# A change to a kernel

A Trainium2 kernel in raw Bass. Each change is traced through the code before it is run; then its result is given, and at the end why.

## The inputs

From the reference program:

~~~python
kernel_name = 'mk_gnn_ffn_d1_gnn_r8_7f80a8'
~~~

The reference program's inputs, by name, type and shape:

~~~text
x: float32 [6250, 256]
src: int32 [200000]
dst: int32 [200000]
edge_type_16: int32 [200000]
edge_weight1: float32 [200000, 1]
L0_gnn_weight: float32 [16, 256, 256]
L0_gnn_gate_weight: float32 [16, 256, 1]
L0_ffn_gate_w: float32 [256, 8]
L0_ffn_gate_b: float32 [8]
L0_ffn_w1: float32 [8, 256, 1024]
L0_ffn_b1: float32 [8, 1024]
L0_ffn_w2: float32 [8, 1024, 256]
L0_ffn_b2: float32 [8, 256]
~~~

## The kernel

This version passes the check below. Parts that the changes do not touch are left out, as marked.

~~~python
import concourse.bass as bass
from concourse import mybir
from contextlib import ExitStack
FP32 = mybir.dt.float32
INT32 = mybir.dt.int32
ALU = mybir.AluOpType
ACT = mybir.ActivationFunctionType
AX = mybir.AxisListType
P = 128
BANKS = 8
BANK = 512
EPS = 1e-5
FLOAT_MAX = 3.4028234663852886e38
NAN_AS, POSINF_AS, NEGINF_AS = 0.0, 10000.0, -10000.0
# ... lines 15 to 20 stand in the diff
class Shapes:
    def __init__(s, x, src, weight, w1, gate_w):
        s.N, s.D = x.shape
        s.E, = src.shape
        s.R = weight.shape[0]
        s.X = gate_w.shape[1]
        s.F = w1.shape[2]
        s.KD = s.D // P
        s.KF = s.F // P
        s.NT = cdiv(s.N, P)
        s.last = s.N - (s.NT - 1) * P
        s.T = cdiv(s.E, P)
        s.T_run = cdiv(s.T, RING) * RING
        s.EC = cdiv(s.T_run, P)
        s.T_pad = s.EC * P
        s.CAP = max(1, -(-5 * s.N // (4 * s.X)))
        s.ST = cdiv(s.CAP, P)
        s.SLOTS = s.X * s.CAP
def build(nc, x, src, dst, rel, norm, weight, gate_weight, gate_w, gate_b, w1, b1, w2, b2, out):
    s = Shapes(x, src, weight, w1, gate_w)
    N, D, R, X, F, KD, KF, NT, T = s.N, s.D, s.R, s.X, s.F, s.KD, s.KF, s.NT, s.T
    CAP, ST = s.CAP, s.ST
    with ExitStack() as ctx:
        def sb(name, shape, dt=FP32):
            return ctx.enter_context(nc.sbuf_tensor(name, shape, dt))
        def sem(name):
            return ctx.enter_context(nc.semaphore(name))
        def dram(name, shape, dt=FP32):
            return nc.dram_tensor(name, shape, dt).ap()
        m = {
            "node_table": dram("node_table", [N, D + R]),
            "message": dram("message_table", [N * R, D]),
            "span_scratch": dram("span_scratch", [6, s.T_pad]),
            "buf": dram("expert_buf", [s.SLOTS, D]),
            "ybuf": dram("expert_out", [s.SLOTS, D]),
        }
        m["x"] = sb("rows", [P, NT, D])
        m["ident"] = sb("ident", [P, P])
        m["iota"] = sb("iota", [P, P])
        m["tri"] = sb("tri", [P, P])
        m["ones"] = sb("ones", [P, P])
        m["mv"] = sb("mean_var", [P, NT, 2])
# ... lines 63 to 67 left out
        m["bank"] = [ctx.enter_context(nc.psum_tensor(f"bank{i}", [P, BANK], FP32)) for i in range(BANKS)]
# ... lines 69 to 74 left out
        with ExitStack() as graph:
# ... lines 76 to 83 left out
            m["steer_dve"] = gsb("steer_dve", [1, s.T_run // GROUP, 3], INT32)
            m["steer_pe"] = gsb("steer_pe", [1, s.T_run // GROUP], INT32)
            m["block_base"] = gsb("block_base", [P, NT])
            m["rel_steps"] = gsb("rel_steps", [P, R])
            m["W"] = gsb("W", [P, KD, R, D])
            prepare(nc, s, m, x, src, dst, rel, norm, weight, gate_weight)
            banded(nc, s, m)
            tables(nc, s, m, gate_weight)
            edges(nc, s, m)
        routing(nc, s, m, x, gate_w, gate_b)
        experts(nc, s, m, w1, b1, w2, b2)
        combine(nc, s, m, out)
def only_if(nc, m, e, wanted, program):
    flag = nc.values_load(m["banded"][0:1, 0:1], engines=[e.engine], min_val=0, max_val=1)
    with e.If(flag == wanted):
        program(e)
    with e.Else():
        e.nop()
def prepare(nc, s, m, x, src, dst, rel, norm, weight, gate_weight):
    N, D, R, KD, NT, T, EC = s.N, s.D, s.R, s.KD, s.NT, s.T, s.EC
    CHUNK = 7
    NCH = cdiv(NT, CHUNK)
    GROUPS = s.T_run // GROUP
    spans = [(c * CHUNK, min((c + 1) * CHUNK, NT)) for c in range(NCH)]
    with ExitStack() as ctx:
        def sb(name, shape, dt=FP32):
            return ctx.enter_context(nc.sbuf_tensor(name, shape, dt))
        def sem(name):
            return ctx.enter_context(nc.semaphore(name))
        GW_rows = sb("GW_rows", [R, D])
        GW = sb("GW", [P, KD, R])
        NODES = 3
        node = [sb(f"node_rows{i}", [P, CHUNK, D + R]) for i in range(NODES)]
        stats = sb("stats", [P, NT, 6])
        TILE_ROWS = 6
        area = sb("edge_area", [P, TILE_ROWS, s.T_pad])
        src_f, dst_f, rel_f, norm_f = (area[:, k, :].rearrange("p (j e) -> p j e", e=P) for k in range(4))
        raw = {"src": src_f.bitcast(INT32), "dst": dst_f.bitcast(INT32), "rel": rel_f.bitcast(INT32), "norm": norm_f}
        MN, B0, B1, BASE, OFF, BAD = range(TILE_ROWS)
        q = sb("tile_facts", [P, TILE_ROWS, EC])
        mx = sb("tile_max", [P, EC])
        t1 = sb("tile_t1", [P, EC])
# ... lines 126 to 132 stand in the diff
        pT, pG, pE = bank[0:2], bank[2:4], bank[4:6]
        x_loaded = m["x_loaded"]
        x_padded = sem("x_padded")
        gw_loaded = sem("gw_loaded")
        gw_in_psum = sem("gw_in_psum")
        gw_ready = sem("gw_ready")
        edges_padded = sem("edges_padded")
        edges_loaded = sem("edges_loaded")
        consts_ready = sem("consts_ready")
        consts_step = sem("consts_step")
        dve_step = sem("dve_step")
        var_ready = sem("var_ready")
        std_ready = sem("std_ready")
        h_ready = sem("h_ready")
        hT_in_psum = sem("hT_in_psum")
        hT_ready = sem("hT_ready")
        gates_in_psum = sem("gates_in_psum")
        gates_ready = sem("gates_ready")
        nodes_stored = [sem(f"nodes_stored{c}") for c in range(NCH)]
        facts_ready = sem("facts_ready")
        facts_stored = sem("facts_stored")
        facts_loaded = sem("facts_loaded")
        cols_ready = sem("cols_ready")
        colT_in_psum = sem("colT_in_psum")
        colT_copied = sem("colT_copied")
        base_in_psum = sem("base_in_psum")
        base_used = sem("base_used")
        def stores_of(c):
            a, b = spans[c]
            return 32 if b == NT and b - a > 1 else 16
        full_tiles = s.E // P
        head = P * (EC - 1)
        EDGE_DMAS = 48 if s.E % P else 32
        NBANKS = cdiv(EC, 4)
        def place(ap, j):
            if j < EC - 1:
                return ap[:, 0:head].rearrange("e (p j) -> e j p", j=EC - 1)[:, j, :]
            return ap[:, head:head + P]
        with nc.Block() as block:
            @block.sync
            def _(sp):
                sp.wait_ge(x_padded, 1)
# ... lines 175 to 195 left out
                for k in range(KD):
                    sp.dma_start(m["W"][:, k, :, :],
# ... lines 198 to 235 left out
            def _(dve):
                chain = [0]
                def link(ins):
                    chain[0] += 1
                    ins.then_inc(dve_step, 1)
                    dve.wait_ge(dve_step, chain[0])
# ... lines 242 to 244 left out
                    for i in range(a, b):
                        last = nc.vector.bn_stats(stats[:, i, :], m["x"][:, i, :])
                    link(last)
                    for i in range(a, b):
                        last = nc.vector.bn_aggr(m["mv"][:, i, :], stats[:, i, :])
                    link(last)
                    nc.vector.tensor_scalar(m["nmr"][:, a:b], m["mv"][:, a:b, 1], EPS, None, ALU.add).then_inc(var_ready, 1)
                moments(0)
                for c, (a, b) in enumerate(spans):
                    if c + 1 < NCH:
                        moments(c + 1)
                    dve.wait_ge(std_ready, c + 1)
                    link(nc.vector.reciprocal(m["rstd"][:, a:b], m["nmr"][:, a:b]))
                    if c >= NODES:
                        dve.wait_ge(nodes_stored[c - NODES], stores_of(c - NODES))
                    for i in range(a, b):
                        nc.vector.tensor_scalar(node[c % NODES][:, i - a, 0:D], m["x"][:, i, :], m["mv"][:, i, 0:1], m["rstd"][:, i:i + 1],
                                                ALU.subtract, ALU.mult).then_inc(h_ready, 1)
                dve.wait_ge(edges_loaded, 4 * EDGE_DMAS)
                link(nc.vector.tensor_copy(dst_f, raw["dst"][:, :, :]))
                nc.vector.tensor_copy(src_f, raw["src"][:, :, :])
                nc.vector.tensor_scalar(rel_f, raw["rel"][:, :, :], float(WINDOW), None, ALU.mult).then_inc(cols_ready, 1)
                nc.vector.tensor_reduce(q[:, MN, :], dst_f, AX.X, ALU.min)
                link(nc.vector.tensor_reduce(mx[:, :], dst_f, AX.X, ALU.max))
                nc.vector.tensor_copy(ti[:, 0, :], q[:, MN, :])
                link(nc.vector.tensor_copy(ti[:, 1, :], mx[:, :]))
                link(nc.vector.tensor_scalar(ti[:, :, :], ti[:, :, :], P.bit_length() - 1, None, ALU.arith_shift_right))
                nc.vector.tensor_copy(q[:, B0, :], ti[:, 0, :])
                link(nc.vector.tensor_copy(q[:, B1, :], ti[:, 1, :]))
                link(nc.vector.tensor_scalar(t1[:, :], q[:, B0, :], float(P), float(P - WINDOW), ALU.mult, ALU.add))
                link(nc.vector.tensor_tensor(q[:, BASE, :], q[:, MN, :], t1[:, :], ALU.min))
                link(nc.vector.tensor_tensor(t1[:, :], q[:, BASE, :], t1[:, :], ALU.is_equal))
                link(nc.vector.tensor_tensor(t2[:, :], mx[:, :], q[:, BASE, :], ALU.subtract))
                link(nc.vector.tensor_scalar(t1[:, :], t1[:, :], float(WINDOW), float(WINDOW), ALU.mult, ALU.add))
                nc.vector.tensor_tensor(q[:, BAD, :], t2[:, :], t1[:, :], ALU.is_ge)
                link(nc.vector.tensor_copy(ti[:, 0, :], q[:, BASE, :]))
                link(nc.vector.tensor_scalar(ti[:, 0, :], ti[:, 0, :], 2 * P - 1, None, ALU.bitwise_and))
                nc.vector.tensor_copy(q[:, OFF, :], ti[:, 0, :])
                dve.wait_ge(colT_in_psum, 4 * NBANKS)
                link(nc.vector.tensor_tensor(rel_f[:, :, 0:P - 1], dst_f[:, :, 0:P - 1], dst_f[:, :, 1:P], ALU.is_gt))
                link(nc.vector.tensor_reduce(t2[:, :], rel_f[:, :, 0:P - 1], AX.X, ALU.add))
                nc.vector.tensor_tensor(q[:, BAD, :], q[:, BAD, :], t2[:, :], ALU.add).then_inc(facts_ready, 1)
# ... lines 287 to 293 stand in the diff
                nc.vector.tensor_reduce(G(SUM0), by_group(B0), AX.X, ALU.add)
                link(nc.vector.tensor_reduce(bad[0:1, 0:1], row(BAD), AX.X, ALU.add))
                nc.vector.tensor_copy(m["group_row"][0:1, :, 0], G(FIRST))
                nc.vector.tensor_tensor(G(BEYOND), G(LAST), G(FIRST), ALU.subtract)
                nc.vector.tensor_copy(G(NEW, 0, 1), G(LAST, 0, 1))
                nc.vector.tensor_tensor(G(NEW, 1), G(LAST, 1), G(LAST, 0, GROUPS - 1), ALU.subtract)
                nc.vector.tensor_copy(G(TRIG, 0, 1), G(FIRST, 0, 1))
                nc.vector.tensor_tensor(G(TRIG, 1), G(FIRST, 1), G(FIRST, 0, GROUPS - 1), ALU.subtract)
# ... lines 302 to 308 stand in the diff
                link(nc.vector.tensor_scalar(G(X1), G(X1), 0.0, None, ALU.is_lt))
                link(nc.vector.tensor_reduce(bad[0:1, 2:3], G(X1), AX.X, ALU.add))
                nc.vector.tensor_scalar(m["group_row"][0:1, :, 1], G(BEYOND), 1.0, None, ALU.add)
                nc.vector.tensor_scalar(bad[0:1, 3:4], G(FIRST, GROUPS - 1), float(NT - 1), None, ALU.not_equal)
                link(nc.vector.tensor_tensor(bad[0:1, 1:2], bad[0:1, 1:2], bad[0:1, 2:3], ALU.add))
                link(nc.vector.tensor_tensor(bad[0:1, 0:1], bad[0:1, 0:1], bad[0:1, 1:2], ALU.add))
                link(nc.vector.tensor_tensor(bad[0:1, 0:1], bad[0:1, 0:1], bad[0:1, 3:4], ALU.add))
                link(nc.vector.tensor_tensor(bad[0:1, 0:1], bad[0:1, 0:1], G(FIRST, 0, 1), ALU.add))
                nxt = fact[0:1, BAD, 0:s.T_run - 1]
                link(nc.vector.tensor_tensor(nxt, fact[0:1, MN, 0:s.T_run - 1], fact[0:1, MN, 1:s.T_run], ALU.is_gt))
                link(nc.vector.tensor_reduce(bad[0:1, 2:3], nxt, AX.X, ALU.add))
                link(nc.vector.tensor_tensor(bad[0:1, 0:1], bad[0:1, 0:1], bad[0:1, 2:3], ALU.add))
                nc.vector.tensor_scalar(m["banded"][0:1, :], bad[0:1, 0:1], 0.0, None, ALU.is_equal)
# ... lines 322 to 331 stand in the diff
                for k, parts in enumerate(((off[:, :, 2], off[:, :, 1], off[:, :, 0]), (off[:, :, 5], off[:, :, 4], off[:, :, 3]),
                                           (G(X0), off[:, :, 7], off[:, :, 6]))):
                    link(nc.vector.scalar_tensor_tensor(G(PACK0 + k), parts[0], 256.0, parts[1], ALU.mult, ALU.add))
                    link(nc.vector.scalar_tensor_tensor(G(PACK0 + k), G(PACK0 + k), 256.0, parts[2], ALU.mult, ALU.add))
                    nc.vector.tensor_copy(m["steer_dve"][0:1, :, k], G(PACK0 + k))
                for k, c0 in enumerate(range(0, s.T_pad, BANK)):
                    c1 = min(c0 + BANK, s.T_pad)
                    key = m["key_of"][:, c0:c1]
                    dve.wait_ge(base_in_psum, k + 1)
                    nc.vector.tensor_tensor(key, m["dst_of"][:, c0:c1], pE[k % 2][:, 0:c1 - c0], ALU.subtract).then_inc(base_used, 1)
                    dve.wait_ge(base_used, k + 1)
                tmp = area[:, MN, :]
                link(nc.vector.tensor_scalar(tmp, m["key_of"][:, :], float(WINDOW), -2.0 * P, ALU.is_ge, ALU.mult))
                link(nc.vector.tensor_tensor(m["key_of"][:, :], m["key_of"][:, :], m["rel8_of"][:, :], ALU.add))
                nc.vector.tensor_tensor(m["key_of"][:, :], m["key_of"][:, :], tmp, ALU.add)
            def gates(act, c):
                a, b = spans[c]
                act.wait_ge(gates_in_psum, b)
                nc.scalar.activation(node[c % NODES][:, 0:b - a, D:D + R], pG[c % 2][:, 0:(b - a) * R].rearrange("p (t r) -> p t r", r=R),
                                     ACT.Sigmoid).then_inc(gates_ready, 1)
            @block.scalar
            def _(act):
                act.wait_ge(gw_in_psum, 1)
                nc.scalar.activation(GW[:, :, :].rearrange("p k r -> p (k r)"), pG[0][:, 0:KD * R], ACT.Copy).then_inc(gw_ready, 1)
                for c, (a, b) in enumerate(spans):
                    act.wait_ge(var_ready, c + 1)
                    nc.scalar.activation(m["nmr"][:, a:b], m["nmr"][:, a:b], ACT.Sqrt).then_inc(std_ready, 1)
                    if c:
                        gates(act, c - 1)
                    for i in range(a, b):
                        act.wait_ge(hT_in_psum, i + 1)
                        nc.scalar.activation(hT[i % 2][:, :, :].rearrange("p k n -> p (k n)"), pT[i % 2][:, 0:KD * P],
                                             ACT.Copy).then_inc(hT_ready, 1)
                gates(act, NCH - 1)
                n = 0
                for name in ("dst_of", "rel8_of", "src_of", "norm_of"):
                    for j0 in range(0, EC, 4):
                        act.wait_ge(colT_in_psum, n + 1)
                        for j in range(j0, min(j0 + 4, EC)):
                            last = nc.scalar.activation(place(m[name], j), pE[n % 2][:, (j - j0) * P:(j - j0 + 1) * P], ACT.Copy)
                        last.then_inc(colT_copied, 1)
                        n += 1
# ... lines 374 to 420 left out
def banded(nc, s, m):
    N, D, R, KD, NT = s.N, s.D, s.R, s.KD, s.NT
# ... lines 423 to 426 left out
    with ExitStack() as ctx:
        def sb(name, shape, dt=FP32):
            return ctx.enter_context(nc.sbuf_tensor(name, shape, dt))
# ... lines 430 to 441 left out
        sums = sb("sums", [P, KD, R, 2 * P])
        zero = sb("zero", [P, 1])
# ... lines 444 to 447 left out
        product = m["bank"][5:7]
# ... lines 449 to 452 left out
        select_ready, tile_summed, tile_added = m["select_ready"], m["summed"], m["added"]
# ... lines 454 to 460 left out
        multiplied = sem("b_multiplied")
        block_out = sem("b_block_out")
# ... lines 463 to 465 left out
        def half(k):
            return sums[:, :, :, k * P:(k + 1) * P].rearrange("p k r n -> p (k r) n")
        def steer(e, table, g, width, top):
            ap = table[0:1, bass.ds(g, 1), :].rearrange("o g q -> o (g q)") if width > 1 else table[0:1, bass.ds(g, 1)]
            _, values = nc.values_load_multi_w_load_instructions(ap, engines=[e.engine], min_val=0, max_val=top)
            return values
        with nc.Block() as block:
# ... lines 473 to 480 left out
            def _(pool):
                def program(pool):
                    def gather_round(b, again):
                        for h in range(SETS):
# ... lines 485 to 487 left out
                            pool.sem_inc(wait_passed, 1)
# ... lines 489 to 499 left out
            def _(dve):
                STEPS = 4
                def program(dve):
# ... lines 503 to 508 left out
                    def weigh(g, b, h):
# ... lines 510 to 516 left out
                        nc.vector.tensor_tensor(gate_hot[:, :, :], rel_hot[:, :, :],
                                                gathered[:, h * GROUP:(h + 1) * GROUP, D:D + R], ALU.mult).then_inc(step_done, 1)
# ... lines 519 to 521 left out
                        nc.vector.tensor_tensor(coef[h % 2][:, :], gate[:, :], m["norm_of"][:, bass.ds(g * GROUP, GROUP)],
                                                ALU.mult).then_inc(step_done, 1)
                        dve.wait_ge(step_done, g * STEPS + 4)
                        for t in range(GROUP):
                            nc.vector.tensor_scalar(select[h % 2][t][:, :], m["iota"][:, :], m["key_of"][:, bass.ds(g * GROUP + t, 1)],
                                                    coef[h % 2][:, t:t + 1], ALU.is_equal, ALU.mult).then_inc(select_ready, 1)
                    def add(at, bank_ap):
                        to = sums[:, :, :, bass.ds(at, WINDOW)]
                        return nc.vector.tensor_tensor(to, to, bank_ap.rearrange("p (k r n) -> p k r n", k=KD, r=R), ALU.add)
                    def add_group(g, h):
                        packs = steer(dve, m["steer_dve"], g, 3, 2 ** 24 - 1)
                        def field(k, shift, top, why):
                            v = packs[k] >> shift if shift else packs[k]
                            return nc.s_assert_within(v & top, 0, top, skip_runtime_bounds_check_because=why)
                        new = field(2, 20, 1, "one bit")
                        dve.reg_add(need, need, new)
                        dve.wait_ge(half_clear, dve.snap(need, min_val=1, max_val=NT + 1))
                        for t in range(GROUP):
                            at = nc.s_assert_within(field(t // 3, 8 * (t % 3), 255, "eight bits"), 0, 2 * P - WINDOW,
                                                    skip_runtime_bounds_check_because="a window ends with its block at the latest")
                            dve.wait_ge(tile_summed, g * GROUP + (t // PER_BANK + 1) * PER_BANK)
                            if not (isinstance(g, int) and g == 0 and t == 0):
                                dve.wait_ge(tile_added, g * GROUP + t)
                            add(at, visit[t // PER_BANK][:, t % PER_BANK * KD * KEYS:(t % PER_BANK + 1) * KD * KEYS]).then_inc(tile_added, 1)
                        beyond = field(2, 19, 1, "one bit")
                        with dve.If(beyond == 0):
                            dve.nop()
                        with dve.Else():
                            tile = field(2, 16, GROUP - 1, "three bits")
                            col = g * GROUP + tile
                            block_no = dve.snap(need, min_val=2, max_val=NT)
                            n = dve.snap(lates, min_val=0, max_val=NT)
# ... lines 554 to 557 left out
                            nc.vector.tensor_scalar(late_key[:, 1:2], late_key[:, 0:1], 0.0, 2.0 * P, ALU.min, ALU.mult).then_inc(late_step, 1)
# ... lines 559 to 562 left out
                            nc.vector.tensor_scalar(late_select[:, :], m["iota"][:, :], late_key[:, 0:1],
                                                    coef[h % 2][:, bass.ds(tile, 1)], ALU.is_equal, ALU.mult).then_inc(late_ready, 1)
                            dve.wait_ge(late_summed, n + 1)
                            dve.wait_ge(tile_added, g * GROUP + GROUP)
                            at = nc.s_assert_within(((block_no - 1) & 1) << (P.bit_length() - 1), 0, P,
                                                    skip_runtime_bounds_check_because="the start of a half")
                            add(at, late[:, 0:KD * KEYS]).then_inc(late_added, 1)
                            dve.reg_add(lates, lates, 1)
                            dve.wait_ge(late_added, n + 1)
                            dve.sem_inc(wait_passed, 1)
                        dve.sem_inc(group_done, 1)
                    nc.vector.memset(zero[:, :], 0.0).then_inc(zero_ready, 1)
                    for h in range(SETS):
                        fetch(h, h)
                    weigh(0, 0, 0)
                    def turn(b, h):
                        g = b * SETS + h
                        weigh(g + 1, b + (h + 1) // SETS, (h + 1) % SETS)
                        add_group(g, h)
                    for h in range(SETS):
                        turn(0, h)
                        fetch(SETS + h, h)
                    with dve.Fori(1, ROUNDS - 1) as b:
                        for h in range(SETS):
                            turn(b, h)
                            fetch(b * SETS + SETS + h, h)
                    for h in range(SETS - 1):
                        turn(ROUNDS - 1, h)
                    add_group(ROUNDS * SETS - 1, SETS - 1)
                only_if(nc, m, dve, 1, program)
            @block.scalar
            def _(act):
                def program(act):
                    act.wait_ge(zero_ready, 1)
                    zeros = zero[:, 0:1].rearrange("p (a b) -> p a b", a=1).broadcast_to([P, KD * R, P])
                    for k in range(2):
                        nc.scalar.activation(half(k), zeros, ACT.Copy).then_inc(half_clear, 1)
                    act.sem_inc(block_out, 1)
                    def emit(d, k):
                        act.wait_ge(multiplied, d + 1)
                        nc.scalar.activation(half(k), zeros, ACT.Copy).then_inc(half_clear, 1)
                        nc.scalar.activation(m["x"][:, bass.ds(d, 1), :].rearrange("p a f -> p (a f)"), product[k][:, 0:D],
                                             ACT.Copy).then_inc(block_out, 1)
                    with act.Fori(0, NT // 2) as j:
                        emit(2 * j, 0)
                        emit(2 * j + 1, 1)
                    if NT % 2:
                        emit(NT - 1, 0)
                only_if(nc, m, act, 1, program)
            @block.tensor
            def _(pe):
                def program(pe):
                    blocks = pe.alloc_register("b_blocks")
# ... lines 616 to 630 stand in the diff
                            if t % PER_BANK == 0 and not (isinstance(b, int) and g == 0):
                                pe.wait_ge(tile_added, g * GROUP - GROUP + t + PER_BANK)
                            pe.wait_ge(select_ready, g * GROUP + t + 1)
                            for f in range(KD):
                                last = nc.tensor.matmul(bank[:, c0 + f * KEYS:c0 + (f + 1) * KEYS],
# ... lines 636 to 642 stand in the diff
                            pe.wait_ge(late_ready, n + 1)
                            for f in range(KD):
                                last = nc.tensor.matmul(late[:, f * KEYS:(f + 1) * KEYS], late_rows[:, f * P:(f + 1) * P],
# ... lines 646 to 666 stand in the diff
                    with pe.Fori(1, ROUNDS) as b:
                        for h in range(SETS):
                            sum_group(b, h)
# ... lines 670 to 676 stand in the diff
    PAIR = BANK // D
    NP = R // PAIR
    with ExitStack() as ctx:
        def sb(name, shape, dt=FP32):
            return ctx.enter_context(nc.sbuf_tensor(name, shape, dt))
        def sem(name):
            return ctx.enter_context(nc.semaphore(name))
        GW_rows = sb("t_GW_rows", [R, D])
        GW = sb("t_GW", [P, KD, R])
        rows = [sb(f"table_rows{i}", [P, R, D]) for i in range(2)]
        h = sb("t_h", [P, D])
        hT = sb("t_hT", [P, KD, P])
        sg = sb("t_sg", [P, R])
        pT, pG = m["bank"][0:2]
        main = m["bank"][4:8]
        MAIN = len(main)
        gw_loaded = sem("t_gw_loaded")
        gw_in_psum = sem("t_gw_in_psum")
        gw_ready = sem("t_gw_ready")
        h_ready = sem("t_h_ready")
        hT_in_psum = sem("t_hT_in_psum")
        hT_ready = sem("t_hT_ready")
        gate_in_psum = sem("t_gate_in_psum")
        gate_ready = sem("t_gate_ready")
        pair_in_psum = sem("t_pair_in_psum")
        rows_ready = sem("t_rows_ready")
        table_stored = [sem(f"table_stored{i}") for i in range(2)]
        with nc.Block() as block:
            @block.sync
            def _(sp):
                def program(sp):
                    sp.dma_start(GW_rows[:, :], gate_weight.rearrange("r d o -> r (d o)")).then_inc(gw_loaded, 16)
                    def store(i, par, n=P):
                        sp.wait_ge(rows_ready, NP * i + NP)
                        at = i * (P * R)
                        rows_of = m["message"][bass.ds(at, P * R), :] if n == P else m["message"][at:at + n * R, :]
                        sp.dma_start(rows_of.rearrange("(p r) o -> p r o", r=R), rows[par][0:n, :, :]).then_inc(table_stored[par], 16)
                    with sp.Fori(0, (NT - 1) // 2) as j:
                        store(2 * j, 0)
                        store(2 * j + 1, 1)
                    for i in range((NT - 1) // 2 * 2, NT):
                        store(i, i % 2, P if i < NT - 1 else s.last)
# ... lines 719 to 722 left out
            def _(dve):
                def program(dve):
                    def step(i, par):
                        nc.vector.tensor_scalar(h[:, :], m["x"][:, bass.ds(i, 1), :].rearrange("p a f -> p (a f)"),
                                                m["mv"][:, bass.ds(i, 1), 0:1].rearrange("p a f -> p (a f)"),
                                                m["rstd"][:, bass.ds(i, 1)], ALU.subtract, ALU.mult).then_inc(h_ready, 1)
                        if not (isinstance(i, int) and i < 2):
                            dve.wait_ge(table_stored[par], 16 * (i // 2) if isinstance(i, int) else 8 * i - 8 * par)
                        dve.wait_ge(gate_ready, i + 1)
                        for j in range(NP):
                            dve.wait_ge(pair_in_psum, NP * i + j + 1)
                            for q in range(PAIR):
                                r = j * PAIR + q
                                last = nc.vector.tensor_scalar(rows[par][:, r, :], main[j % MAIN][:, q * D:(q + 1) * D],
                                                               sg[:, r:r + 1], None, ALU.mult)
# ... lines 738 to 758 left out
            def _(pe):
                def program(pe):
# ... lines 761 to 765 left out
                    def step(i, first=False):
# ... lines 767 to 774 left out
                        for j in range(NP):
                            if not (first and j < MAIN):
                                pe.wait_ge(rows_ready, NP * i + j - (MAIN - 1))
                            for k in range(KD):
                                last = nc.tensor.matmul(main[j % MAIN][:, :], hT[:, k, :],
                                                        m["W"][:, k, j * PAIR:(j + 1) * PAIR, :].rearrange("p r o -> p (r o)"),
# ... lines 781 to 786 left out
def edges(nc, s, m):
    N, D, R, NT = s.N, s.D, s.R, s.NT
    ROUNDS = s.T_run // RING
    with ExitStack() as ctx:
        def sb(name, shape, dt=FP32):
            return ctx.enter_context(nc.sbuf_tensor(name, shape, dt))
# ... lines 793 to 811 left out
        def span(e, g):
            _, values = nc.values_load_multi_w_load_instructions(
                m["group_row"][0:1, bass.ds(g, 1), :].rearrange("o g q -> o (g q)"),
                engines=[e.engine], min_val=0, max_val=NT)
            return values
        with nc.Block() as block:
            @block.gpsimd
            def _(pool):
                def program(pool):
                    def gather_round(b, again):
                        for h in range(SETS):
# ... lines 823 to 825 left out
                            pool.sem_inc(wait_passed, 1)
# ... lines 827 to 836 left out
            def _(dve):
                def program(dve):
                    nc.vector.tensor_scalar(rel_of[:, :], m["rel8_of"][:, :], 1.0 / WINDOW, None, ALU.mult).then_inc(rel_ready, 1)
                    dve.wait_ge(rel_ready, 1)
                    nc.vector.scalar_tensor_tensor(row_of[:, :], m["src_of"][:, :], float(R), rel_of[:, :],
                                                   ALU.mult, ALU.add).then_inc(row_ready, 1)
# ... lines 843 to 848 left out
                    def visit_group(g):
                        block0, blocks = span(dve, g)
                        with dve.Fori(0, blocks) as v:
                            n = dve.snap(visits, min_val=0, max_val=VISITS)
                            at = nc.s_assert_within(block0 + v, 0, NT - 1, skip_runtime_bounds_check_because=
                                                    "block0 + blocks - 1 is the last block of the group")
                            nc.vector.tensor_scalar(shifted[:, :], m["dst_of"][:, bass.ds(g * GROUP, GROUP)],
                                                    m["block_base"][:, bass.ds(at, 1)], None,
                                                    ALU.subtract).then_inc(shifted_ready, 1)
                            dve.wait_ge(shifted_ready, n + 1)
                            for t in range(GROUP):
                                nc.vector.tensor_scalar(select[t][:, :], m["iota"][:, :], shifted[:, t:t + 1],
                                                        m["norm_of"][:, bass.ds(g * GROUP + t, 1)], ALU.is_equal, ALU.mult)
# ... lines 862 to 864 left out
                            to = m["x"][:, bass.ds(at, 1), :].rearrange("p a f -> p (a f)")
                            nc.vector.tensor_tensor(to, to, total[:, 0:D], ALU.add).then_inc(visit_added, 1)
                            dve.wait_ge(visit_added, n + 2)
                            dve.reg_add(visits, visits, 1)
                        dve.sem_inc(group_done, 1)
# ... lines 870 to 879 left out
            def _(pe):
                def program(pe):
                    visits = pe.alloc_register("pe_visits")
                    pe.reg_mov(visits, 0)
                    def sum_group(b, h):
                        _, blocks = span(pe, b * SETS + h)
                        for t in range(GROUP):
                            pe.wait_ge(rows_gathered[h * GROUP + t], 16 * b + 16)
                        pe.sem_inc(wait_passed, 1)
                        with pe.Fori(0, blocks):
                            n = pe.snap(visits, min_val=0, max_val=VISITS)
# ... lines 891 to 895 left out
                            pe.reg_add(visits, visits, 1)
# ... lines 897 to 900 left out
def routing(nc, s, m, x, gate_w, gate_b):
    N, D, X, KD, NT, CAP = s.N, s.D, s.X, s.KD, s.NT, s.CAP
# ... lines 903 to 905 left out
    with ExitStack() as ctx:
        def sb(name, shape, dt=FP32):
            return ctx.enter_context(nc.sbuf_tensor(name, shape, dt))
# ... lines 909 to 950 left out
        with nc.Block() as block:
# ... lines 952 to 979 left out
            def _(dve):
                chain = [0]
                def link(ins):
                    chain[0] += 1
                    ins.then_inc(step_done, 1)
                    dve.wait_ge(step_done, chain[0])
                for c in range(NCH):
# ... lines 987 to 1000 left out
                    for i in range(a, b):
                        nc.vector.tensor_scalar(h2[:, i, :], m["x"][:, i, :], m["mv"][:, i, 0:1], m["rstd"][:, i:i + 1],
                                                ALU.subtract, ALU.mult).then_inc(h2_ready, 1)
# ... lines 1004 to 1017 left out
                nc.vector.tensor_tensor(m_share[:, :], top[:, :], den[:, :], ALU.mult)
                e3 = eid[:, :].rearrange("p (o e) -> p o e", o=1).broadcast_to([P, NT, X])
                link(nc.vector.tensor_scalar(hot[:, :, :], hot[:, :, :], -float(X), float(X), ALU.mult, ALU.add))
# ... lines 1021 to 1032 left out
                link(nc.vector.tensor_tensor(b[:, :, :], b[:, :, :], hot[:, :, :], ALU.mult))
                link(nc.vector.tensor_reduce(pos[:, :], b[:, :, :], AX.X, ALU.add))
                link(nc.vector.tensor_scalar(pos[:, :], pos[:, :], -1.0, None, ALU.add))
                nc.vector.tensor_scalar(kept[:, :], pos[:, :], float(CAP), None, ALU.is_lt)
                nc.vector.tensor_scalar(token[:, :], token[:, :], float(N), None, ALU.is_lt)
                link(nc.vector.tensor_scalar(pos[:, :], pos[:, :], float(CAP - 1), 0.0, ALU.min, ALU.max))
                link(nc.vector.scalar_tensor_tensor(slot_f[:, :], which[:, :], float(CAP), pos[:, :], ALU.mult, ALU.add))
                nc.vector.tensor_copy(m_slot[:, :], slot_f[:, :])
                link(nc.vector.tensor_tensor(m_share[:, :], m_share[:, :], kept[:, :], ALU.mult))
                link(nc.vector.tensor_tensor(kept[:, :], kept[:, :], token[:, :], ALU.mult))
                link(nc.vector.tensor_scalar(kept[:, :], kept[:, :], -float(s.SLOTS), float(s.SLOTS), ALU.mult, ALU.add))
# ... lines 1044 to 1081 left out
def experts(nc, s, m, w1, b1, w2, b2):
    D, X, F, KD, KF, CAP, ST = s.D, s.X, s.F, s.KD, s.KF, s.CAP, s.ST
    PER = BANK // P
# ... lines 1085 to 1087 left out
    with ExitStack() as ctx:
        def sb(name, shape, dt=FP32):
            return ctx.enter_context(nc.sbuf_tensor(name, shape, dt))
# ... lines 1091 to 1100 left out
        mid = [sb(f"hidden{i}", [P, KF, PER * P]) for i in range(2)]
# ... lines 1102 to 1126 left out
        before = [sum(counts[p] for _, p in turns[:k]) for k in range(NTURN + 1)]
        def tile_rows(p, t):
            return min(P, CAP - (p * PER + t) * P)
        with nc.Block() as block:
# ... lines 1131 to 1177 left out
            def _(act):
# ... lines 1179 to 1181 left out
                def hidden(r, k):
# ... lines 1183 to 1186 left out
                    for f in range(KF):
                        act.wait_ge(hid_in_psum, (r * NTURN + k) * KF + f + 1)
                        nc.scalar.activation(mid[k % 2][:, f, 0:widths[p]], pH[f % NH][:, 0:widths[p]], ACT.Relu,
# ... lines 1190 to 1225 left out
            def _(pe):
# ... lines 1227 to 1229 left out
                def transposes(r, k):
# ... lines 1231 to 1233 left out
                    if not (isinstance(r, int) and r == 0 and k == 0):
# ... lines 1235 to 1253 left out
                def layer2(r, k, first):
                    q, p = turns[k]
                    for t in range(counts[p]):
# ... lines 1257 to 1259 left out
                        for f in range(KF):
                            if t == 0:
                                pe.wait_ge(hid_ready, (r * NTURN + k) * KF + f + 1)
                            last = nc.tensor.matmul(pY[(before[k] + t) % NY][0:n, 0:D], mid[k % 2][:, f, t * P:t * P + n],
# ... lines 1264 to 1280 left out
def combine(nc, s, m, out):
    N, D, NT = s.N, s.D, s.NT
# ... lines 1283 to 1285 left out
    with ExitStack() as ctx:
        def sb(name, shape, dt=FP32):
            return ctx.enter_context(nc.sbuf_tensor(name, shape, dt))
# ... lines 1289 to 1309 left out
        with nc.Block() as block:
# ... lines 1311 to 1319 left out
            def _(dve):
                for i in range(NT):
                    dve.wait_ge(gathered[i % RY], 16 * (i // RY + 1))
                    nc.vector.scalar_tensor_tensor(res[:, i, :], y[i % RY][:, :], m["share"][:, i:i + 1], m["x"][:, i, :],
                                                   ALU.mult, ALU.add, accum_out=row_sum[:, i:i + 1]).then_inc(res_ready, 1)
                dve.wait_ge(res_ready, NT)
                nc.vector.tensor_scalar(row_sum[:, :], row_sum[:, :], 0.0, 0.0, ALU.mult, ALU.is_equal).then_inc(step_done, 1)
# ... lines 1327 to 1355 left out
        with nc.Block() as block:
            def finite(e):
                return nc.values_load(flag_int[0:1, 0:1], engines=[e.engine], min_val=0, max_val=1)
            @block.gpsimd
            def _(pool):
                with pool.If(finite(pool) == 0):
                    with pool.Fori(0, NT) as i:
                        pool.wait_ge(clean_index, i + 1)
                        pool.sem_inc(wait_passed, 1)
                        nc.gpsimd.indirect_dma_start(y1[:, :], None, m["ybuf"],
                                                     bass.IndirectOffsetOnAxis(ap=slot1[:, :], axis=0)).then_inc(clean_gathered, 16)
                with pool.Else():
                    pool.nop()
            @block.vector
            def _(dve):
                with dve.If(finite(dve) == 0):
# ... lines 1372 to 1374 left out
                    with dve.Fori(0, NT) as i:
                        STEPS = 7
                        count = [0]
                        def link(ins):
                            count[0] += 1
                            ins.then_inc(clean_step, 1)
                            dve.wait_ge(clean_step, i * STEPS + count[0])
                            dve.sem_inc(wait_passed, 1)
                        nc.vector.tensor_copy(slot1[:, :], m["slot"][:, bass.ds(i, 1)]).then_inc(clean_index, 1)
                        dve.wait_ge(clean_gathered, i * 16 + 16)
                        link(nc.vector.tensor_scalar(t1[:, :], y1[:, :], m["share"][:, bass.ds(i, 1)], None, ALU.mult))
# ... lines 1386 to 1394 left out
                with dve.Else():
                    dve.nop()
            @block.sync
            def _(sp):
                with sp.If(finite(sp) == 0):
# ... lines 1400 to 1405 left out
                with sp.Else():
                    sp.nop()
# ... lines 1408 to 1424 left out
~~~

## The check

Each version is built for the chip and then run in the instruction-level simulator with its race detector on. The run must end, and the outputs must be finite and agree with the reference within bounds. A version can fail by a data race, a semaphore race, a deadlock, NaN or inf, wrong values, a read of memory that it has not written, or a refusal by the build. The simulator fills memory that was never written with NaN and refuses most reads of bytes that still belong to an earlier tile.

## Change 1, to the kernel above

~~~diff
--- before.py
+++ after.py
@@ -15,6 +15,7 @@
 GROUP = 8
 SETS = 4
 WINDOW = 8
+PIECES = 3
 RING = SETS * GROUP
 def cdiv(a, b):
     return (a + b - 1) // b
@@ -126,7 +127,7 @@
         t2 = sb("tile_t2", [P, EC])
         ti = sb("tile_int", [P, 2, EC], INT32)
         fact = area[0:1, :, :]
-        g = sb("group_facts", [1, 12, GROUPS])
+        g = sb("group_facts", [1, 13, GROUPS])
         bad = sb("bad", [1, 4])
         hT = [sb(f"hT{i}", [P, KD, P]) for i in range(2)]
         bank = m["bank"]
@@ -287,7 +288,7 @@
                 dve.wait_ge(facts_loaded, 16)
                 row = lambda k: fact[0:1, k, 0:s.T_run]
                 by_group = lambda k: row(k).rearrange("o (g t) -> o g t", t=GROUP)
-                FIRST, LAST, SUM0, NEW, TRIG, BEYOND, ODD, PACK0, PACK1, PACK2, X0, X1 = range(12)
+                FIRST, LAST, SUM0, NEW, TRIG, BEYOND, ODD, PACK0, PACK1, PACK2, X0, X1, NEAR = range(13)
                 G = lambda k, a=0, b=GROUPS: g[0:1, k, a:b]
                 nc.vector.tensor_reduce(G(FIRST), by_group(B0), AX.X, ALU.min)
                 nc.vector.tensor_reduce(G(LAST), by_group(B1), AX.X, ALU.max)
@@ -302,7 +303,15 @@
                 link(nc.vector.tensor_scalar(G(X0), G(FIRST), float(GROUP), float(GROUP - 1), ALU.mult, ALU.add))
                 link(nc.vector.tensor_tensor(G(X0), G(X0), G(SUM0), ALU.subtract))
                 link(nc.vector.tensor_tensor(G(X1), G(BEYOND), G(TRIG), ALU.add))
+                link(nc.vector.tensor_tensor(G(X1, 1), G(X1, 1), G(TRIG, 0, GROUPS - 1), ALU.add))
                 link(nc.vector.tensor_tensor(G(X1), G(X1), G(NEW), ALU.max))
+                nc.vector.tensor_copy(G(NEAR, 0, 1), G(TRIG, 0, 1))
+                link(nc.vector.tensor_tensor(G(NEAR, 1), G(TRIG, 1), G(TRIG, 0, GROUPS - 1), ALU.add))
+                for k in range(2, PIECES):
+                    link(nc.vector.tensor_tensor(G(NEAR, k), G(NEAR, k), G(TRIG, 0, GROUPS - k), ALU.add))
+                link(nc.vector.tensor_tensor(G(X1), G(X1), G(NEAR), ALU.max))
+                link(nc.vector.scalar_tensor_tensor(G(X1, GROUPS - PIECES + 1), G(TRIG, GROUPS - PIECES + 1), 2.0,
+                                                    G(X1, GROUPS - PIECES + 1), ALU.mult, ALU.max))
                 link(nc.vector.tensor_scalar(G(X1), G(X1), 1.0, None, ALU.is_gt))
                 link(nc.vector.tensor_reduce(bad[0:1, 1:2], G(X1), AX.X, ALU.add))
                 link(nc.vector.tensor_tensor(G(X1), G(NEW), G(TRIG), ALU.min))
@@ -322,10 +331,13 @@
                 link(nc.vector.tensor_copy(m["steer_pe"][0:1, :], G(FIRST)))
                 link(nc.vector.tensor_scalar(m["steer_pe"][0:1, :], m["steer_pe"][0:1, :], 1, None, ALU.bitwise_and))
                 link(nc.vector.tensor_copy(G(ODD), m["steer_pe"][0:1, :]))
-                link(nc.vector.tensor_scalar(G(ODD), G(ODD), -1.0, 2.0, ALU.mult, ALU.add))
+                link(nc.vector.tensor_scalar(G(ODD), G(ODD), -float(PIECES), float(PIECES + 1), ALU.mult, ALU.add))
                 link(nc.vector.tensor_tensor(G(ODD), G(ODD), G(TRIG), ALU.mult))
-                link(nc.vector.scalar_tensor_tensor(G(ODD), G(BEYOND), 4.0, G(ODD), ALU.mult, ALU.add))
-                nc.vector.tensor_copy(m["steer_pe"][0:1, :], G(ODD))
+                link(nc.vector.scalar_tensor_tensor(G(X1), G(BEYOND), 8.0, G(ODD), ALU.mult, ALU.add))
+                for k in range(1, PIECES):
+                    link(nc.vector.tensor_tensor(G(ODD), G(ODD), G(TRIG), ALU.add))
+                    link(nc.vector.tensor_tensor(G(X1, k), G(X1, k), G(ODD, 0, GROUPS - k), ALU.add))
+                nc.vector.tensor_copy(m["steer_pe"][0:1, :], G(X1))
                 off = by_group(OFF)
                 link(nc.vector.scalar_tensor_tensor(G(X0), G(BEYOND), float(GROUP), G(X0), ALU.mult, ALU.add))
                 link(nc.vector.scalar_tensor_tensor(G(X0), G(NEW), 2.0 * GROUP, G(X0), ALU.mult, ALU.add))
@@ -616,15 +628,18 @@
                     pe.reg_mov(blocks, 0)
                     lates = pe.alloc_register("b_pe_lates")
                     pe.reg_mov(lates, 0)
-                    def multiply(k):
-                        for r in range(R):
-                            for f in range(KD):
-                                last = nc.tensor.matmul(product[k][:, 0:D], sums[:, f, r, k * P:(k + 1) * P], m["W"][:, f, r, :],
-                                                        start=r == 0 and f == 0, stop=r == R - 1 and f == KD - 1)
-                        last.then_inc(multiplied, 1)
+                    def multiply(k, piece):
+                        steps = [(r, f) for r in range(R) for f in range(KD)]
+                        n = len(steps)
+                        for at in range(piece * n // PIECES, (piece + 1) * n // PIECES):
+                            r, f = steps[at]
+                            last = nc.tensor.matmul(product[k][:, 0:D], sums[:, f, r, k * P:(k + 1) * P], m["W"][:, f, r, :],
+                                                    start=at == 0, stop=at == n - 1)
+                        if piece == PIECES - 1:
+                            last.then_inc(multiplied, 1)
                     def sum_group(b, h):
                         g = b * SETS + h
-                        sign, = steer(pe, m["steer_pe"], g, 1, 7)
+                        sign, = steer(pe, m["steer_pe"], g, 1, 15)
                         for t in range(GROUP):
                             bank = visit[t // PER_BANK]
                             c0 = t % PER_BANK * KD * KEYS
@@ -636,7 +651,31 @@
                                                         gathered[:, h * GROUP + t, f * P:(f + 1) * P], select[h % 2][t][:, :],
                                                         start=True, stop=True)
                             last.then_inc(tile_summed, 1)
-                        with pe.If(sign < 4):
+                        piece = nc.s_assert_within(sign & 7, 0, 2 * PIECES, skip_runtime_bounds_check_because="piece and half")
+                        def choose(codes):
+                            if len(codes) == 1:
+                                k, p = divmod(codes[0] - 1, PIECES)
+                                if p == 0:
+                                    d = pe.snap(blocks, min_val=0, max_val=NT)
+                                    pe.wait_ge(tile_added, g * GROUP)
+                                    pe.wait_ge(block_out, d + 1)
+                                    pe.sem_inc(wait_passed, 1)
+                                    pe.reg_add(blocks, blocks, 1)
+                                multiply(k, p)
+                                pe.nop()
+                                return
+                            mid = codes[len(codes) // 2]
+                            with pe.If(piece < mid):
+                                choose(codes[:len(codes) // 2])
+                            with pe.Else():
+                                choose(codes[len(codes) // 2:])
+                            pe.nop()
+                        if not (isinstance(b, int) and g == 0):
+                            with pe.If(piece == 0):
+                                pe.nop()
+                            with pe.Else():
+                                choose(range(1, 2 * PIECES + 1))
+                        with pe.If(sign < 8):
                             pe.nop()
                         with pe.Else():
                             n = pe.snap(lates, min_val=0, max_val=NT)
@@ -646,21 +685,6 @@
                                                         late_select[:, :], start=True, stop=True)
                             last.then_inc(late_summed, 1)
                             pe.reg_add(lates, lates, 1)
-                        if isinstance(b, int) and g == 0:
-                            return
-                        done = nc.s_assert_within(sign & 3, 0, 2, skip_runtime_bounds_check_because="zero, or one plus a parity")
-                        with pe.If(done == 0):
-                            pe.nop()
-                        with pe.Else():
-                            d = pe.snap(blocks, min_val=0, max_val=NT)
-                            pe.wait_ge(tile_added, g * GROUP)
-                            pe.wait_ge(block_out, d + 1)
-                            pe.sem_inc(wait_passed, 1)
-                            with pe.If(done == 1):
-                                multiply(0)
-                            with pe.Else():
-                                multiply(1)
-                            pe.reg_add(blocks, blocks, 1)
                     pe.wait_ge(m["w_loaded"], 16 * KD)
                     for h in range(SETS):
                         sum_group(0, h)
@@ -670,7 +694,8 @@
                     pe.wait_ge(tile_added, s.T_run)
                     pe.wait_ge(group_done, ROUNDS * SETS)
                     pe.wait_ge(block_out, NT)
-                    multiply((NT - 1) % 2)
+                    for p in range(PIECES):
+                        multiply((NT - 1) % 2, p)
                 only_if(nc, m, pe, 1, program)
 def tables(nc, s, m, gate_weight):
     N, D, R, KD, NT = s.N, s.D, s.R, s.KD, s.NT
~~~

### Trace

1. The hunks in order.
- `PIECES = 3` is a new constant.
- `group_facts` grows from 12 to 13 rows of GROUPS floats on one partition.
- The new row is named `NEAR` = 12.
- The banded test adds TRIG[g-1] to X1, then a three-group sum of TRIG in `NEAR`, then 2*TRIG for the last two groups.
- `steer_pe` is built in `X1`: 8*BEYOND plus a code 1..6.
- `multiply(k)` becomes `multiply(k, piece)` on `product[k]`, with `multiplied` raised only by the last piece.
- `steer` takes top 15. The block product moves ahead of the late section and is chosen by a tree of `If`s.
- The old tail is removed, with its waits on `tile_added` and `block_out` and its `reg_add(blocks)`. The final product runs all pieces.

2. Index shapes of the new tests. `G(X1, 1)` and `G(TRIG, 0, GROUPS - 1)` both hold GROUPS-1 elements. `G(NEAR, k)` and `G(TRIG, 0, GROUPS - k)` agree for k=2. The `scalar_tensor_tensor` covers groups GROUPS-2 and GROUPS-1 in all three operands. Every operand is SBUF on partition 0, so quadrants match and the operations are ordinary VectorE ones.

3. Who writes `NEAR` before its first read? Element 0 comes from `tensor_copy(G(NEAR, 0, 1), G(TRIG, 0, 1))` and elements 1 onward from the linked add. The copy itself is not linked, but the linked add follows it on VectorE, which the Trainium skill gives as a strict FIFO queue, and the link's wait covers both before the k=2 add. TRIG was written before the linked X0 operations. All 13 rows lie inside the enlarged tensor.

4. Does reusing `X1` for the steer code destroy something? Its last earlier read is the linked reduce into `bad[0:1, 2:3]`. The packing afterwards reads X0, `off` and PACK rows, so nothing later needs the old X1.

5. The code by hand. FIRST odd gives ODD = -3+4 = 1; FIRST even gives 4; times TRIG. FIRST=1 at group tb means block 0 is complete, half 0, code 1. `divmod(0, 3)` is (0,0). FIRST=2 gives code 4, `divmod(3, 3)` = (1,0), half 1 for block 1. The loop k=1 makes ODD 2 (or 5) and adds it at tb+1; k=2 makes 3 (or 6) at tb+2. ODD stays 0 where TRIG is 0. With at most one TRIG per three groups the codes never add onto each other, so the maximum is 8+6 = 14, below 15, and `sign & 7` is at most 6. Each addition is linked.

6. The tree. `range(1, 7)` splits at 4 into 1..3 and 4..6. 1..3 splits at 2 into [1] and [2,3], and the latter at 3. All six leaves are reached by their own code. An inner `Else` before an outer `Else` also occurs under `only_if`, where `program` contains its own pairs; the pairing therefore matches a structure this builder already lowers.

7. `multiply`. With n = R*KD steps, the slices at 0, n//3, 2n//3 and n meet without gap. `start` falls only at step 0 and `stop` only at n-1. For n=32 the slices are 0..9, 10..20, 21..31. Could another matmul clear the open group's bits between pieces? The Trainium skill's PSUM page limits a start's clearing to its own bank and quadrants. `product` is banks 5 and 6; the tile sums go to `visit`, and late sums to `late`, whose bank lines are left out. Two products are never open together, as `NEAR` at most 1 ensures.

8. Deadlock question: can DVE need a cleared half while PE cannot reach the last piece? Let block b trigger at tb; its half is next needed by block b+2. If b+2 first appears as LAST while FIRST is b+1, BEYOND is 1 there. The test BEYOND[g]+TRIG[g]+TRIG[g-1] at most 1 forbids g=tb and g=tb+1. At g=tb+2, DVE stops on `half_clear`. PE in `sum_group(tb+2)` needs `tile_added` only up to group tb+1, which is done, and its selects came from `weigh(tb+2)` in the previous turn. It then runs piece 2 before the late section, `multiplied` rises, ACT clears, DVE proceeds, and `late_ready` follows. The new ordering breaks the cycle.

9. The other way for b+2 to appear is FIRST = LAST = b+2 at a group with TRIG. `NEAR` puts that at tb+3 or later, when piece 2 has been issued. Closed.

10. Piece 0 itself: `wait_ge(tile_added, g * GROUP)` needs group g-1. If g-1 introduces b+1 with BEYOND, it needs block b-1 cleared. b-1 triggered at g-3 or earlier, so its piece 2 ran by g-1 and before that group's late part. `block_out` at least d+1 needs only ACT to emit block d-1, whose `multiplied` is already issued.

11. Data race: pieces 1 and 2 read half k without fresh waits while DVE adds. Piece 0's `tile_added` wait covers all adds up to group tb-1. A late add in tb-1 goes to block b+1's half. Groups tb and tb+1 have BEYOND 0, so every window lies in block b+1's half, since BASE is capped at P-8 inside its block. In tb+2 an add into half k must follow `half_clear`, hence piece 2. PE matmuls complete in program order, as the Trainium skill's TensorE page states, so `multiplied` on the last piece covers the earlier reads.

12. The removed block's waits and register step. Both waits, `wait_passed` and `reg_add(blocks)` reappear in each p==0 leaf, executed once per block. `product[k]` was last read by ACT for block d-2, already emitted under `block_out >= d+1`. No duty was lost.

13. End of the run. A trigger at GROUPS-3 places piece 2 in GROUPS-1. Triggers in the last two groups give 2*TRIG > 1 and turn `banded` off, so the table path computes the result. The tail waits `block_out` NT, then three pieces give one `multiplied`, total NT, matching ACT's emits. At g==0 no piece can exist, because FIRST[0] nonzero adds to `bad`.

14. Weighing. No fault was found. The riskiest new access is piece 2's read of half k in group tb+2 beside DVE's first add for block b+2; `dve.wait_ge(half_clear, ...)`, guarded by the widened X1 test, closes it. The remaining doubt is register use in the nested branches and the unseen bank of `late`. The forecast is a pass.

Verdict before the run: it passes the check (chance of passing: 85 in 100).

### Result

The version passed the check.

## Why change 1 passed

A near version deadlocked:

~~~text
DeadlockException: Deadlock detected!
simulate(): machine quiescent with 14 timeline(s) still parked — deadlock:
  Core 0: DVE waits for ACT, ACT waits for PE, PE waits for DVE.
  The program has branches, so an instruction said to be still to come may never run.
  Core 0: DVE is stuck at I-3367 (EventSemaphore, just before kernel.py:542): b_half_clear (Sem184) is 4 and must be >= 5. ACT I-4414 (Activation, kernel.py:615) adds 1 on each pass of its loop, and ACT is stuck in that loop at I-4414; 2 more instructions would add to it.
[cut]
~~~

From that version to this one:

~~~diff
--- before.py
+++ after.py
@@ -652,16 +652,4 @@
                                                         start=True, stop=True)
                             last.then_inc(tile_summed, 1)
-                        with pe.If(sign < 8):
-                            pe.nop()
-                        with pe.Else():
-                            n = pe.snap(lates, min_val=0, max_val=NT)
-                            pe.wait_ge(late_ready, n + 1)
-                            for f in range(KD):
-                                last = nc.tensor.matmul(late[:, f * KEYS:(f + 1) * KEYS], late_rows[:, f * P:(f + 1) * P],
-                                                        late_select[:, :], start=True, stop=True)
-                            last.then_inc(late_summed, 1)
-                            pe.reg_add(lates, lates, 1)
-                        if isinstance(b, int) and g == 0:
-                            return
                         piece = nc.s_assert_within(sign & 7, 0, 2 * PIECES, skip_runtime_bounds_check_because="piece and half")
                         def choose(codes):
@@ -683,8 +671,19 @@
                                 choose(codes[len(codes) // 2:])
                             pe.nop()
-                        with pe.If(piece == 0):
+                        if not (isinstance(b, int) and g == 0):
+                            with pe.If(piece == 0):
+                                pe.nop()
+                            with pe.Else():
+                                choose(range(1, 2 * PIECES + 1))
+                        with pe.If(sign < 8):
                             pe.nop()
                         with pe.Else():
-                            choose(range(1, 2 * PIECES + 1))
+                            n = pe.snap(lates, min_val=0, max_val=NT)
+                            pe.wait_ge(late_ready, n + 1)
+                            for f in range(KD):
+                                last = nc.tensor.matmul(late[:, f * KEYS:(f + 1) * KEYS], late_rows[:, f * P:(f + 1) * P],
+                                                        late_select[:, :], start=True, stop=True)
+                            last.then_inc(late_summed, 1)
+                            pe.reg_add(lates, lates, 1)
                     pe.wait_ge(m["w_loaded"], 16 * KD)
                     for h in range(SETS):
~~~

The likeliest break was a cycle among PE, DVE and ACT in the third group of a block's product. If block b is complete at group tb, the last third of its product is issued in group tb+2, and only that piece does `last.then_inc(multiplied, 1)`. In that same group block b+2 may first appear. DVE then stops at `dve.wait_ge(half_clear, ...)`, which ACT raises only after `multiplied`, while PE's late section needs `late_ready`, which DVE raises only after that wait.

Here the `choose(...)` section stands before `pe.wait_ge(late_ready, n + 1)`, so the piece is out before PE makes that wait. The widened X1 test keeps BEYOND at 0 in tb and tb+1, and NEAR keeps triggers at least three groups apart.

The near version had the late section first. Its message names the cycle DVE, ACT, PE and shows `b_half_clear` at 4 where 5 is needed: two opening clears and two emits, with the third emit missing. PE's instruction is not in the printed part of the message; the diff shows that it is the wait on `late_ready`, since in effect only the order of the late section and the pieces differs, and the X1 test lets the two meet in one group only at a last piece. The rule comes from the code's waits and each engine's program order. The simulator pass does not settle the chip.

The trace in hindsight. The forecast was right. Step 8 decided it: it found that PE must run piece 2 before the late section, which is what the near version's deadlock confirms. Step 14 names the data access of piece 2 as the riskiest place, whereas the near version's run points to the order in step 8; both rest on the same `half_clear` wait. Step 7 left the bank of `late` open because its line is left out. The pass settles that, and the register doubt of step 14, for the simulated run only.

To carry over. When work that releases another engine is split and its last part moved to a later group, check that this part is issued before any wait in that group whose setter may itself be waiting for the release.
